# A change to a kernel

A Trainium2 kernel in Tile. Each change is traced through the code before it is run; then its result is given, and at the end why.

## The inputs

From the reference program:

~~~python
kernel_name = 'mk_xattn_ffn_d1_seqx_r2_5da952'
~~~

The reference program's inputs, by name, type and shape:

~~~text
x: float32 [16, 512, 512]
ctx_2048: float32 [16, 512, 1024]
mask_BxS2_if0: int32 [16, 512]
L0_xattn_W_in: float32 [512, 512]
L0_xattn_b_in: float32 [512]
L0_xattn_g_res: float32 [512]
L0_xattn_g_init: float32 [1024]
L0_ffn_W_r: float32 [512, 512]
L0_ffn_W_k: float32 [512, 512]
L0_ffn_W_v: float32 [512, 512]
L0_ffn_mu_r: float32 [512]
L0_ffn_mu_k: float32 [512]
~~~

## The kernel

This version passes the check below.

~~~python
import math
from contextlib import ExitStack
import numpy as np
import concourse.bass as bass
import concourse.tile as tile
from concourse import mybir
from concourse._compat import with_exitstack
F32 = mybir.dt.float32
F32R = mybir.dt.float32r
F16 = mybir.dt.float16
BF16 = mybir.dt.bfloat16
I32 = mybir.dt.int32
AF = mybir.ActivationFunctionType
ALU = mybir.AluOpType
AX = mybir.AxisListType
PSUM = bass.MemoryType.PSUM
DRAM = bass.MemoryType.DRAM
P = 128
ENGINES = ("tensor", "vector", "scalar", "gpsimd", "sync")
T = 512
D = 512
DG = 1024
NJ = 4
NC = 4
EPSILON = 0.001
BCOEF = float(np.exp(np.float32(-EPSILON)))
ADEC = -math.expm1(-EPSILON)
class InOrder:
    def __init__(self, tc):
        for name in ENGINES:
            setattr(self, name, InOrderEngine(tc, getattr(tc.nc, name)))
class InOrderEngine:
    def __init__(self, tc, engine):
        self._tc, self._engine = tc, engine
    def __getattr__(self, name):
        op = getattr(self._engine, name)
        def issue(*args, **kwargs):
            return self._tc.keep_in_program_order(op(*args, **kwargs))
        return issue
@with_exitstack
def block_kernel(
    ctx: ExitStack,
    tc: tile.TileContext,
    x: bass.AP,
    xT: bass.AP,
    cx: bass.AP,
    mask: bass.AP,
    winT: bass.AP,
    brow: bass.AP,
    ginit: bass.AP,
    wrT: bass.AP,
    wkT: bass.AP,
    wvT: bass.AP,
    cols_d: bass.AP,
    consts_d: bass.AP,
    tri_d: bass.AP,
    out: bass.AP,
):
    nc = InOrder(tc)
    NB = x.shape[0]
    cpool = ctx.enter_context(tc.tile_pool(name="cpool", bufs=1))
    wpool = ctx.enter_context(tc.tile_pool(name="wpool", bufs=1))
    xpool = ctx.enter_context(tc.tile_pool(name="xpool", bufs=3))
    rpool = ctx.enter_context(tc.tile_pool(name="rpool", bufs=2))
    apool = ctx.enter_context(tc.tile_pool(name="apool", bufs=4))
    gpool = ctx.enter_context(tc.tile_pool(name="gpool", bufs=5))
    hpool = ctx.enter_context(tc.tile_pool(name="hpool", bufs=4))
    tpool = ctx.enter_context(tc.tile_pool(name="tpool", bufs=2))
    spool = ctx.enter_context(tc.tile_pool(name="spool", bufs=3))
    dpool = ctx.enter_context(tc.tile_pool(name="dpool", bufs=3, space=DRAM))
    ps_mm = ctx.enter_context(tc.tile_pool(name="ps_mm", bufs=3, space=PSUM))
    ps_tr = ctx.enter_context(tc.tile_pool(name="ps_tr", bufs=4, space=PSUM))
    ps_c = ctx.enter_context(tc.tile_pool(name="ps_c", bufs=1, space=PSUM))
    x_of, raw_of, xh_of, mv_of, rs_of, s_of, cx_of, sq_of = ({} for _ in range(8))
    pc_of, pa_of, pk_of, pr_of, pw_of, tr_of, pm_of = ({} for _ in range(7))
    r2_of, y_of, pv_of, m_of, kr_of, ka_of, sg_of = ({} for _ in range(7))
    def load_raw(b):
        raw_of[b] = []
        for h in range(2):
            t = rpool.tile([P, 2, T], F32, tag="raw", name=f"raw{b}_{h}")
            nc.sync.dma_start(
                t, xT[b].rearrange("(p cc) t -> p cc t", cc=NC)[:, 2 * h : 2 * h + 2]
            )
            raw_of[b].append(t)
    def load_x(b):
        t = xpool.tile([P, NJ, D], F32, tag="x", name=f"x{b}")
        nc.sync.dma_start(t, x[b].rearrange("(p j) d -> p j d", j=NJ))
        x_of[b] = t
    def load_ctx(b, j):
        t = gpool.tile([P, DG], F32, tag="cx", name=f"cx{b}_{j}")
        nc.sync.dma_start(t, cx[b].rearrange("(p j) d -> p j d", j=NJ)[:, j])
        cx_of[(b, j)] = t
    tri = cpool.tile([P, P], F16, name="tri")
    ones = cpool.tile([P, P], F16, name="ones")
    consts = cpool.tile([P, 3, P], F32, name="consts")
    iota, scan_m, ident = consts[:, 0], consts[:, 1], consts[:, 2]
    b_bc = cpool.tile([P, D], F32, name="b_bc")
    g_bc = cpool.tile([P, D], F32, name="g_bc")
    cols = cpool.tile([P, 3, NC], F32, name="cols")
    g_c, mu = cols[:, 0], cols[:, 1:3]
    om = cpool.tile([P, 2, NC], F32, name="om")
    msk = cpool.tile([P, NC, NB], I32, name="msk")
    mhalf = cpool.tile([P, NJ], F32, name="mhalf")
    plug = cpool.tile([P, NB, NJ], I32, name="plug")
    wh, wl, wstage = {}, {}, {}
    def load_w(nm, src, tag):
        wstage[nm] = []
        for h in range(2):
            t = hpool.tile([P, 2, D], F32, tag=tag, name=f"ws{nm}{h}")
            for g in range(2):
                nc.sync.dma_start(t[:, g], src[:, 2 * h + g])
            wstage[nm] += [t[:, 0], t[:, 1]]
        wh[nm] = wpool.tile([P, NC, D], F32R, name=f"wh{nm}")
        wl[nm] = wpool.tile([P, NC, D], F32R, name=f"wl{nm}")
    def hi_w(nm, c):
        nc.scalar.copy(wh[nm][:, c], wstage[nm][c])
    def lo_w(nm, c, eng):
        eng.tensor_tensor(
            wl[nm][:, c], wstage[nm][c], wh[nm][:, c].bitcast(F32), ALU.subtract
        )
    def prep_wa_mean():
        gm = tpool.tile([P, NC, P], F32, tag="pv", name="gm")
        nc.vector.tensor_scalar(
            gm, g_c.unsqueeze(2).broadcast_to([P, NC, P]), 1.0 / D, None, ALU.mult
        )
        pm = ps_mm.tile([P, D], F32, tag="mm", name="pm")
        for c in range(NC):
            nc.tensor.matmul(
                pm, gm[:, c], wstage["a"][c], start=(c == 0), stop=(c == NC - 1)
            )
        pm_of["a"] = pm
    def prep_wa(c):
        w = wstage["a"][c]
        nc.vector.scalar_tensor_tensor(
            w, w, g_c[:, c : c + 1], pm_of["a"], ALU.mult, ALU.subtract
        )
        hi_w("a", c)
    hj = cpool.tile([P, 2, NC, NB], F32, name="hj")
    ohj = cpool.tile([P, NC, NB, NJ], F16, name="ohj")
    lh_of, cp_of = [], {}
    def limbs():
        lm = tpool.tile([P, NC, 3, NB], I32, tag="pv", name="lm")
        nc.vector.tensor_scalar(lm[:, :, 0], msk, 2047, None, ALU.bitwise_and)
        nc.vector.tensor_scalar(
            lm[:, :, 1], msk, 11, 2047, ALU.arith_shift_right, ALU.bitwise_and
        )
        nc.vector.tensor_scalar(lm[:, :, 2], msk, 22, None, ALU.arith_shift_right)
        lh = tpool.tile([P, NC, 3, NB], F16, tag="kr", name="lh")
        nc.vector.tensor_copy(lh, lm)
        pc = ps_c.tile([P, NC, 3, NB], F32, tag="c", name="pcum")
        for c in range(NC):
            for k in range(c + 1):
                nc.tensor.matmul(
                    pc[:, c], tri if k == c else ones, lh[:, k], start=(k == 0), stop=(k == c)
                )
        lh_of.append(pc)
    def boundaries():
        pc = lh_of.pop()
        cum = tpool.tile([P, 3, NC, NB], I32, tag="kr", name="cum")
        for w in range(3):
            nc.vector.tensor_copy(cum[:, w], pc[:, :, w])
        for w, sh in ((1, 11), (2, 22)):
            nc.vector.tensor_scalar(cum[:, w], cum[:, w], sh, None, ALU.logical_shift_left)
        neg = tpool.tile([P, NC, NB], I32, tag="sg", name="neg")
        v = cum[:, 0]
        nc.vector.memset(neg, -1)
        for t in (cum[:, 1], cum[:, 2], msk, neg):
            nc.gpsimd.tensor_tensor(v, v, t, ALU.add)
        nc.vector.tensor_scalar(neg, v, 31, T, ALU.arith_shift_right, ALU.bitwise_and)
        nc.gpsimd.tensor_tensor(v, v, neg, ALU.add)
        nc.vector.tensor_scalar(cum[:, 1], v, 2, None, ALU.arith_shift_right)
        nc.vector.tensor_scalar(cum[:, 2], v, 3, None, ALU.bitwise_and)
        nc.vector.tensor_copy(hj, cum[:, 1:3])
        nc.vector.tensor_tensor(
            ohj,
            hj[:, 1].unsqueeze(3).broadcast_to([P, NC, NB, NJ]),
            iota[:, 0:NJ].unsqueeze(1).unsqueeze(1).broadcast_to([P, NC, NB, NJ]),
            ALU.is_equal,
        )
    def make_plug(b0, n, eng):
        cp = ps_c.tile([P, n * (NJ + 1)], F32, tag="c", name=f"cp{b0}")
        cnt = cp[:, : n * NJ].rearrange("p (b j) -> p b j", j=NJ)
        pb = cp[:, n * NJ :]
        for b in range(b0, b0 + n):
            ohp = tpool.tile([P, NC, P], F16, tag="pv", name=f"ohp{b}")
            eng.tensor_tensor(
                ohp,
                hj[:, 0, :, b].unsqueeze(2).broadcast_to([P, NC, P]),
                iota.unsqueeze(1).broadcast_to([P, NC, P]),
                ALU.is_equal,
            )
            for c in range(NC):
                nc.tensor.matmul(
                    cnt[:, b - b0], ohp[:, c], ohj[:, c, b], start=(c == 0), stop=(c == NC - 1)
                )
        cp_of[b0] = cnt, pb
    def end_plug(b0, n):
        cnt, pb = cp_of.pop(b0)
        bm = spool.tile([P, n, NJ], F16, tag="bm", name=f"bm{b0}", bufs=1)
        nc.vector.tensor_scalar(bm, cnt, 1.0, None, ALU.min)
        for j in range(1, NJ):
            nc.vector.tensor_tensor(bm[:, :, j], bm[:, :, j], bm[:, :, j - 1], ALU.add)
        nc.tensor.matmul(pb, tri, bm[:, :, NJ - 1], start=True, stop=True)
        pf = spool.tile([P, n, NJ], F32, tag="pf", name=f"pf{b0}", bufs=1)
        nc.vector.tensor_tensor(pf, bm, pb.unsqueeze(2).broadcast_to([P, n, NJ]), ALU.add)
        nc.vector.tensor_scalar(pf, pf, -1.0, 0.0, ALU.add, ALU.max)
        nc.vector.tensor_copy(plug[:, b0 : b0 + n], pf)
    def x_hi(b, c, tag="xh"):
        pool = apool if tag == "xh" else hpool
        t = pool.tile([P, 2, T], F32R, tag=tag, name=f"xh{b}_{c}")
        nc.scalar.copy(t[:, 0], raw_of[b][c // 2][:, c % 2])
        xh_of[b, c] = t
    def x_lo(b, c, eng):
        t = xh_of[b, c]
        eng.tensor_tensor(
            t[:, 1], raw_of[b][c // 2][:, c % 2], t[:, 0].bitcast(F32), ALU.subtract
        )
    def stat1(b, j):
        if j == 0:
            mv_of[b] = (
                spool.tile([P, NJ, 6], F32, tag="st", name=f"st{b}"),
                spool.tile([P, NJ, 2], F32, tag="mv", name=f"mv{b}"),
            )
        st, mv = mv_of[b]
        nc.vector.bn_stats(st[:, j], x_of[b][:, j])
        nc.vector.bn_aggr(mv[:, j], st[:, j])
    def stat1_act(b):
        sm = spool.tile([P, NJ, 2], F32, tag="st", name=f"sm{b}")
        mv_of[b] = sm, spool.tile([P, NJ, 2], F32, tag="mv", name=f"mv{b}")
        for j in range(NJ):
            jk = tpool.tile([P, D], BF16, tag="junk", name=f"jm{b}_{j}", bufs=1)
            nc.scalar.activation(jk, x_of[b][:, j], AF.Copy, accum_out=sm[:, j, 0:1])
        nc.vector.tensor_scalar(sm[:, :, 1], sm[:, :, 0], -1.0 / D, None, ALU.mult)
        for j in range(NJ):
            jk = tpool.tile([P, D], BF16, tag="junk", name=f"jv{b}_{j}", bufs=1)
            nc.scalar.activation(
                jk, x_of[b][:, j], AF.Square, bias=sm[:, j, 1:2], accum_out=sm[:, j, 0:1]
            )
        nc.vector.tensor_scalar(mv_of[b][1][:, :, 1], sm[:, :, 0], 1.0 / D, None, ALU.mult)
    def stat1_end(b, dma=True):
        _, mv = mv_of.pop(b)
        rs = spool.tile([P, NJ], F32, tag="rs", name=f"rs{b}")
        nc.vector.tensor_scalar(rs, mv[:, :, 1], 1.0 + 1e-5, 1e-10, ALU.mult, ALU.add)
        nc.gpsimd.tensor_tensor(rs, rs, mhalf, ALU.pow)
        rs_of[b] = rs
        if dma:
            nc.gpsimd.dma_start(
                x_of[b], b_bc.unsqueeze(1).broadcast_to([P, NJ, D]), accum_op=ALU.add
            )
    def add_b(b, j, eng):
        eng.tensor_tensor(x_of[b][:, j], x_of[b][:, j], b_bc, ALU.add)
    def sq(b, j):
        if j == 0:
            sq_of[b] = spool.tile([P, NJ], F32, tag="sq", name=f"sq{b}")
        jk = tpool.tile([P, DG], BF16, tag="junk", name=f"jk{b}_{j}", bufs=1)
        nc.scalar.activation(jk, cx_of[b, j], AF.Square, accum_out=sq_of[b][:, j : j + 1])
    def sq_end(b):
        nc.vector.tensor_scalar(sq_of[b], sq_of[b], 1.0 / DG, 1e-5, ALU.mult, ALU.add)
        nc.gpsimd.tensor_tensor(sq_of[b], sq_of[b], mhalf, ALU.pow)
    def scan_u(b, j):
        u = cx_of[b, j][:, :D]
        nc.vector.scalar_tensor_tensor(
            u, u, sq_of[b][:, j : j + 1], g_bc, ALU.mult, ALU.mult
        )
    def scan_u2(b, j):
        u = cx_of[b, j][:, :D]
        nc.scalar.activation(u, u, AF.Copy, scale=sq_of[b][:, j : j + 1])
        nc.gpsimd.tensor_tensor(u, u, g_bc, ALU.mult)
    def scan_c(b, j):
        u = cx_of[b, j][:, :D]
        nc.vector.scalar_tensor_tensor(
            u, cx_of[b, j - 1][:, :D], ADEC, u, ALU.mult, ALU.add
        )
    def scan_mm(b):
        pc = ps_c.tile([P, D], F32, tag="c", name=f"pc{b}")
        nc.tensor.matmul(pc, scan_m, cx_of[b, NJ - 1][:, :D], start=True, stop=True)
        pc_of[b] = pc
        s_of[b] = dpool.tile([T, D], F32, tag="dr", name=f"dr{b}")
    def scan_s(b, j):
        u = cx_of[b, j][:, :D]
        nc.vector.scalar_tensor_tensor(u, pc_of[b], ADEC ** (j + 1), u, ALU.mult, ALU.add)
        nc.sync.dma_start(s_of[b].rearrange("(p j) d -> p j d", j=NJ)[:, j], u)
    def mm3(ps, lh, rh):
        n = 0
        for q, w in ((0, 0), (0, 1), (1, 0)):
            for c in range(NC):
                nc.tensor.matmul(
                    ps, lh(c, q, w), rh(c, q, w), start=(n == 0), stop=(n == 3 * NC - 1)
                )
                n += 1
    W2 = lambda nm, w: (wh, wl)[w][nm]
    def a_mm(b, j, pool=None):
        pool, tag = pool or (ps_mm, "mm")
        ps = pool.tile([P, D], F32, tag=tag, name=f"pa{b}_{j}")
        sl = slice(j * P, (j + 1) * P)
        mm3(ps, lambda c, q, w: xh_of[b, c][:, q, sl], lambda c, q, w: W2("a", w)[:, c])
        pa_of[b, j] = ps
    def a_mm4(b, banks):
        pss = []
        for j, (pool, tag) in enumerate(banks):
            pa_of[b, j] = pool.tile([P, D], F32, tag=tag, name=f"pa{b}_{j}")
            pss.append(pa_of[b, j])
        for n, (q, w) in enumerate(((0, 0), (0, 1), (1, 0))):
            for j in range(NJ):
                for c in range(NC):
                    nc.tensor.matmul(
                        pss[j],
                        xh_of[b, c][:, q, j * P : (j + 1) * P],
                        W2("a", w)[:, c],
                        start=(n == 0 and c == 0),
                        stop=(n == 2 and c == NC - 1),
                    )
    def a_end(b, j):
        xt = x_of[b][:, j]
        nc.vector.scalar_tensor_tensor(
            xt, pa_of.pop((b, j)), rs_of[b][:, j : j + 1], xt, ALU.mult, ALU.add
        )
    def gather(b, j):
        nc.gpsimd.indirect_dma_start(
            out=x_of[b][:, j],
            out_offset=None,
            in_=s_of[b],
            in_offset=bass.IndirectOffsetOnAxis(ap=plug[:, b, j : j + 1], axis=0),
            compute_op=ALU.add,
        )
    def stat2(b, j):
        st = spool.tile([P, 6], F32, tag="st2", name=f"st2{b}_{j}", bufs=4)
        mv = spool.tile([P, 2], F32, tag="mv2", name=f"mv2{b}_{j}", bufs=4)
        r = spool.tile([P, 2], F32, tag="r2", name=f"r2{b}_{j}", bufs=4)
        nc.vector.bn_stats(st, x_of[b][:, j])
        nc.vector.bn_aggr(mv, st)
        nc.vector.tensor_scalar(r[:, 0:1], mv[:, 1:2], 1e-5, None, ALU.add)
        nc.gpsimd.tensor_tensor(r[:, 0:1], r[:, 0:1], mhalf[:, 0:1], ALU.pow)
        r2_of[b, j] = (mv, r)
    def bias2(b, j):
        mv, r = r2_of[b, j]
        nc.vector.scalar_tensor_tensor(
            r[:, 1:2], mv[:, 0:1], -1.0, r[:, 0:1], ALU.mult, ALU.mult
        )
    def norm2(b, j):
        mv, r = r2_of.pop((b, j))
        y = tpool.tile([P, D], F32, tag="y", name=f"y{b}_{j}")
        nc.scalar.activation(
            y, x_of[b][:, j], AF.Identity, scale=r[:, 0:1], bias=r[:, 1:2]
        )
        y_of[b, j] = y
    def transp(b, j):
        if j == 0:
            tr_of[b] = [
                ps_tr.tile([P, T], F32, tag="tr", name=f"tr{b}_{c}") for c in range(NC)
            ]
        y = y_of.pop((b, j))
        for c in range(NC):
            nc.tensor.transpose(
                tr_of[b][c][:, j * P : (j + 1) * P], y[:, c * P : (c + 1) * P], ident
            )
    def mix_prev(b, w, c):
        pt, o = tr_of[b][c], om[:, w, c : c + 1]
        pv = tpool.tile([P, T], F32, tag="pv", name=f"pv{b}_{w}_{c}")
        nc.vector.memset(pv[:, 0:1], 0.0)
        nc.scalar.activation(pv[:, P:], pt[:, : T - P], AF.Copy, scale=o)
        nc.scalar.activation(pv[:, 1:P], pt[:, T - P : T - 1], AF.Copy, scale=o)
        pv_of[b, w, c] = pv
    def mix(b, w, c):
        pv = pv_of[b, w, c]
        nc.vector.scalar_tensor_tensor(
            pv, tr_of[b][c], mu[:, w, c : c + 1], pv, ALU.mult, ALU.add
        )
    def mix_hi(b, w, c):
        pv = pv_of[b, w, c]
        t = hpool.tile([P, 2, T], F32R, tag=f"m{w}", name=f"m{b}_{w}_{c}")
        nc.scalar.copy(t[:, 0], pv)
        m_of[b, w, c] = t
    def mix_lo(b, w, c):
        t = m_of[b, w, c]
        nc.vector.tensor_tensor(
            t[:, 1], pv_of.pop((b, w, c)), t[:, 0].bitcast(F32), ALU.subtract
        )
    def k_mm(b, d):
        ps = ps_mm.tile([P, T], F32, tag="mm", name=f"pk{b}_{d}")
        sl = slice(d * P, (d + 1) * P)
        mm3(ps, lambda c, q, w: W2("k", w)[:, c, sl], lambda c, q, w: m_of[b, 1, c][:, q])
        pk_of[b, d] = ps
    def k_relu(b, d):
        kr = tpool.tile([P, T], F32, tag="kr", name=f"kr{b}_{d}")
        nc.scalar.activation(kr, pk_of[b, d], AF.Relu)
        kr_of[b, d] = kr
    def k_sq(b, d):
        kr = kr_of[b, d]
        nc.vector.scalar_tensor_tensor(kr, pk_of.pop((b, d)), 0.0, kr, ALU.max, ALU.mult)
    def k_hi(b, d):
        kr = kr_of[b, d]
        t = hpool.tile([P, 2, T], F32R, tag="ka", name=f"ka{b}_{d}")
        nc.scalar.copy(t[:, 0], kr)
        ka_of[b, d] = t
    def k_lo(b, d, eng):
        t = ka_of[b, d]
        eng.tensor_tensor(t[:, 1], kr_of.pop((b, d)), t[:, 0].bitcast(F32), ALU.subtract)
    def r_mm(b, j):
        ps = ps_mm.tile([P, D], F32, tag="mm", name=f"pr{b}_{j}")
        sl = slice(j * P, (j + 1) * P)
        mm3(ps, lambda c, q, w: m_of[b, 0, c][:, q, sl], lambda c, q, w: W2("r", w)[:, c])
        pr_of[b, j] = ps
    def r_sig(b, j):
        sg = tpool.tile([P, D], F32, tag="sg", name=f"sg{b}_{j}")
        nc.scalar.activation(sg, pr_of.pop((b, j)), AF.Sigmoid)
        sg_of[b, j] = sg
    def v_mm(b, j):
        ps = ps_mm.tile([P, D], F32, tag="mm", name=f"pw{b}_{j}")
        sl = slice(j * P, (j + 1) * P)
        mm3(ps, lambda c, q, w: ka_of[b, c][:, q, sl], lambda c, q, w: W2("v", w)[:, c])
        pw_of[b, j] = ps
    def v_end(b, j):
        sg = sg_of.pop((b, j))
        nc.vector.tensor_tensor(sg, pw_of.pop((b, j)), sg, ALU.mult)
        nc.gpsimd.tensor_tensor(x_of[b][:, j], x_of[b][:, j], sg, ALU.add)
    def store(b, j0, j1):
        nc.sync.dma_start(
            out[b].rearrange("(p j) d -> p j d", j=NJ)[:, j0:j1], x_of[b][:, j0:j1]
        )
    def heat(n):
        ps = ps_tr.tile([P, D], F32, tag="tr", name=f"heat{n}")
        for _ in range(n):
            nc.tensor.matmul(ps, ones, hot, start=True, stop=True)
    DVE, POOL = nc.vector, nc.gpsimd
    nc.vector.memset(mhalf, -0.5)
    nc.vector.memset(ones, 1.0)
    hot = tpool.tile([P, D], F16, tag="y", name="hot")
    nc.vector.memset(hot, 0.0)
    warm = spool.tile([P, NJ], F32, tag="sq", name="warm")
    nc.scalar.activation(warm, mhalf, AF.Sigmoid)
    wsrc = {
        "a": winT.rearrange("(p cc) e -> p cc e", cc=NC),
        "k": wkT.rearrange("(cc p) e -> p cc e", p=P),
        "r": wrT.rearrange("(cc p) e -> p cc e", p=P),
        "v": wvT.rearrange("(cc p) e -> p cc e", p=P),
    }
    NA = min(3, NB)
    J = range(NJ)
    MM, TR, CC = (ps_mm, "mm"), (ps_tr, "tr"), (ps_c, "c")
    nc.scalar.dma_start(cols, cols_d)
    load_w("a", wsrc["a"], "ka")
    nc.scalar.dma_start(msk, mask)
    nc.scalar.dma_start(tri, tri_d)
    load_raw(0)
    nc.scalar.dma_start(consts, consts_d)
    for j in J:
        load_ctx(0, j)
    load_x(0)
    nc.scalar.dma_start(g_bc, ginit[0:D].partition_broadcast(P))
    nc.scalar.dma_start(b_bc, brow.partition_broadcast(P))
    load_raw(1)
    load_x(1)
    nc.vector.tensor_scalar(om, mu, -1.0, 1.0, ALU.mult, ALU.add)
    heat(9)
    limbs()
    prep_wa_mean()
    boundaries()
    for c in range(NC):
        x_hi(0, c)
        x_lo(0, c, POOL)
    for c in range(NC):
        prep_wa(c)
        if c:
            lo_w("a", c - 1, DVE)
    lo_w("a", 3, DVE)
    a_mm4(0, (MM, MM, MM, TR))
    nc.vector.tensor_scalar(g_bc, g_bc, BCOEF, None, ALU.mult)
    for j in J:
        sq(0, j)
    sq_end(0)
    for j in J:
        stat1(0, j)
        if j == 1:
            make_plug(0, min(4, NB), DVE)
    stat1_end(0, dma=False)
    for j in J:
        add_b(0, j, POOL)
    for j in J:
        scan_u(0, j)
        if j:
            scan_c(0, j)
    load_raw(2)
    for c in range(NC):
        x_hi(1, c, "m1")
        x_lo(1, c, DVE if c % 2 else POOL)
    for j in J:
        a_end(0, j)
    end_plug(0, min(4, NB))
    a_mm(1, 0, TR)
    scan_mm(0)
    for j in J:
        scan_s(0, j)
    for j in J:
        load_ctx(1, j)
    load_w("k", wsrc["k"], "ka")
    load_x(2)
    stat1_act(1)
    for j in J:
        gather(0, j)
    a_mm(1, 1, TR)
    a_mm(1, 2, TR)
    a_mm(1, 3, MM)
    stat1_end(1, dma=False)
    for c in range(NC):
        x_hi(2, c)
        x_lo(2, c, DVE if c % 2 else POOL)
    for j in J:
        add_b(1, j, DVE)
        a_end(1, j)
    a_mm(2, 0, MM)
    a_mm(2, 1, MM)
    for j in J:
        stat2(0, j)
        if j:
            bias2(0, j - 1)
            norm2(0, j - 1)
        if j == 2:
            transp(0, 0)
            transp(0, 1)
    a_mm(2, 2, MM)
    bias2(0, 3)
    norm2(0, 3)
    transp(0, 2)
    transp(0, 3)
    a_mm(2, 3, CC)
    load_w("r", wsrc["r"], "ka")
    for c in range(NC):
        hi_w("k", c)
        lo_w("k", c, POOL)
    mix_prev(0, 1, 0)
    mix(0, 1, 0)
    for c in range(NC):
        if c < 3:
            mix_prev(0, 1, c + 1)
        mix_hi(0, 1, c)
        mix_lo(0, 1, c)
        if c < 3:
            mix(0, 1, c + 1)
    for j in J:
        sq(1, j)
    sq_end(1)
    stat1_act(2)
    stat1_end(2, dma=False)
    for j in J:
        add_b(2, j, DVE)
        a_end(2, j)
    for j in J:
        scan_u2(1, j)
        if j:
            scan_c(1, j)
    load_raw(3)
    load_w("v", wsrc["v"], "ka")
    for nm in "rv":
        for c in range(NC):
            hi_w(nm, c)
            lo_w(nm, c, POOL)
    mix_prev(0, 0, 0)
    R_AT, V_AT = (8, 9, 11, 13), (10, 12, 14, 15)
    for i in range(NB):
        n1, n2, n3 = i + 1 < NB, i + 2 < NB, i + 3 < NB
        xa = n1 and i >= 2
        late = (4, 2)[i] if i < 2 else 0
        for s in range(16):
            if s < 4:
                if xa:
                    a_mm(i + 1, s)
            elif s < 8:
                k_mm(i, s - 4)
            elif s in R_AT:
                r_mm(i, R_AT.index(s))
            else:
                v_mm(i, V_AT.index(s))
            if s == 0 and i:
                v_end(i - 1, 3)
                store(i - 1, 2, 4)
                if n2:
                    load_x(i + 2)
            if xa and 1 <= s <= 4:
                a_end(i + 1, s - 1)
                gather(i + 1, s - 1)
            if s == 4 and i == 0 and n1:
                scan_mm(1)
                for j in J:
                    scan_s(1, j)
                for j in J:
                    if n2:
                        load_ctx(2, j)
            if i < 2 and n1 and s == 5:
                for j in J:
                    gather(i + 1, j)
            if s < 4:
                mix(i, 0, s)
                mix_hi(i, 0, s)
                if s < 3:
                    mix_prev(i, 0, s + 1)
                mix_lo(i, 0, s)
            if 5 <= s <= 8:
                k_relu(i, s - 5)
                k_sq(i, s - 5)
                k_hi(i, s - 5)
                k_lo(i, s - 5, DVE)
            o = 0 if xa else 3
            if n1 and 3 + o <= s <= 7 + o:
                if s > 3 + o:
                    bias2(i + 1, s - 4 - o)
                if s < 7 + o:
                    stat2(i + 1, s - 3 - o)
            o = 0 if xa else 2
            if n1 and s in (6 + o, 7 + o):
                norm2(i + 1, s - 6 - o)
            if n1 and s == 8 + o:
                transp(i + 1, 0)
                transp(i + 1, 1)
                norm2(i + 1, 2)
            if n1 and s == 9 + o:
                norm2(i + 1, 3)
            if n1 and s == 10 + o:
                transp(i + 1, 2)
                transp(i + 1, 3)
            if n2 and 3 <= s - late <= 6:
                sq(i + 2, s - late - 3)
                if s - late == 6:
                    sq_end(i + 2)
            if s - 1 in R_AT:
                r_sig(i, R_AT.index(s - 1))
            if s - 1 in V_AT:
                v_end(i, V_AT.index(s - 1))
            if n2 and i and s in (4, 7, 9):
                for j in {4: (0,), 7: (1, 2), 9: (3,)}[s]:
                    stat1(i + 2, j)
                if s == 9:
                    stat1_end(i + 2)
            t = s - late
            if n2 and t in (7, 8):
                scan_u2(i + 2, 2 * t - 14)
                scan_u2(i + 2, 2 * t - 13)
            if n2 and t in (8, 9):
                for j in ((1,), (2, 3))[t - 8]:
                    scan_c(i + 2, j)
            if n2 and t == 10:
                scan_mm(i + 2)
            if n2 and t in (10, 11):
                scan_s(i + 2, 2 * t - 20)
                scan_s(i + 2, 2 * t - 19)
                if t == 11 and n3:
                    for j in J:
                        load_ctx(i + 3, j)
            if n2 and i and 10 <= s <= 13:
                x_hi(i + 2, s - 10)
                x_lo(i + 2, s - 10, POOL)
                if s == 13 and n3:
                    load_raw(i + 3)
            if s == 14:
                store(i, 0, 2)
            o = 11 if xa else 12
            if n1 and o <= s <= o + 3:
                c = s - o
                if c == 0:
                    mix_prev(i + 1, 1, 0)
                    mix(i + 1, 1, 0)
                if c < 3:
                    mix_prev(i + 1, 1, c + 1)
                mix_hi(i + 1, 1, c)
                mix_lo(i + 1, 1, c)
                if c < 3:
                    mix(i + 1, 1, c + 1)
            if n1 and s == 15:
                mix_prev(i + 1, 0, 0)
            if s == 13 and i in (1, 4, 7):
                b0 = 4 * (i // 3 + 1)
                if b0 < NB:
                    make_plug(b0, min(4, NB - b0), DVE)
                    end_plug(b0, min(4, NB - b0))
    v_end(NB - 1, 3)
    store(NB - 1, 2, 4)
def prepare(inputs):
    A = {k: np.asarray(v) for k, v in inputs.items()}
    x = A["x"]
    NB = x.shape[0]
    c32 = np.ascontiguousarray
    q = np.arange(P)
    dlt = q[None, :] - q[:, None] - 1
    with np.errstate(under="ignore"):
        sc = np.where(dlt >= 0, np.exp(math.log(ADEC) * 4.0 * np.maximum(dlt, 0)), 0.0)
    return {
        "x": c32(x),
        "xT": c32(x.reshape(NB, P, NJ, D).transpose(0, 3, 2, 1)).reshape(NB, D, T),
        "cx": c32(A["ctx_2048"]),
        "mask": c32(A["mask_BxS2_if0"].reshape(NB, NC, P).transpose(2, 1, 0)),
        "winT": c32(A["L0_xattn_W_in"].T),
        "brow": c32(A["L0_xattn_b_in"]),
        "ginit": c32(A["L0_xattn_g_init"]),
        "wrT": c32(A["L0_ffn_W_r"].T),
        "wkT": c32(A["L0_ffn_W_k"].T),
        "wvT": c32(A["L0_ffn_W_v"].T),
        "cols_d": c32(
            np.stack(
                [
                    A["L0_xattn_g_res"].reshape(P, NC),
                    A["L0_ffn_mu_r"].reshape(NC, P).T,
                    A["L0_ffn_mu_k"].reshape(NC, P).T,
                ],
                axis=1,
            )
        ),
        "consts_d": np.stack(
            [np.tile(q.astype(np.float32), (P, 1)), sc.astype(np.float32), np.eye(P, dtype=np.float32)],
            axis=1,
        ),
        "tri_d": (q[:, None] < q[None, :]).astype(np.float16),
    }
def kernel(**inputs):
    import concourse.bacc as bacc
    from concourse.bass_utils import run_bass_kernel_spmd
    arrays = prepare(inputs)
    nc = bacc.Bacc("TRN2", target_bir_lowering=False, num_devices=1)
    args = {
        k: nc.dram_tensor(k, v.shape, mybir.dt.from_np(v.dtype), kind="ExternalInput").ap()
        for k, v in arrays.items()
    }
    o = nc.dram_tensor("out", arrays["x"].shape, F32, kind="ExternalOutput").ap()
    with tile.TileContext(nc) as tc:
        block_kernel(tc, **args, out=o)
    r = run_bass_kernel_spmd(nc, [arrays], core_ids=[0])
    return r.results[0]["out"]
~~~

## The check

Each version is built for the chip and then run in the instruction-level simulator with its race detector on. The run must end, and the outputs must be finite and agree with the reference within bounds. A version can fail by a data race, a semaphore race, a deadlock, NaN or inf, wrong values, a read of memory that it has not written, or a refusal by the build. The simulator fills memory that was never written with NaN and refuses most reads of bytes that still belong to an earlier tile. Tile gives a tile its slot at its first write; tiles of one tag take their slots in the order in which the code first writes them, while other ready work may be reordered; a deadlock over slots is found when the kernel is built. The race detector takes semaphore waits and drains, with what follows from them, as order. Queue order serves between TensorE's matmuls and transposes, except in the row-tile case below; on another engine it does not order a compute instruction's write after an earlier compute instruction's read, whatever the distance. It also counts as data races, when nothing orders them, two engines on one PSUM bank and 32-partition quadrant, reads included; two matmuls from different row tiles of one tiling mode into one bank and quadrant; and two Pool instructions in which different Q7 cores both read or both write the same 16 partitions, the cores being counted from each operand's start partition. A wait on an engine's compute instruction covers its earlier compute instructions. Most reads of SBUF or PSUM bytes last written under another tensor's name are refused, padding included.

## Change 1, to the kernel above

~~~diff
--- before.py
+++ after.py
@@ -118,17 +118,16 @@
         eng.tensor_tensor(
             wl[nm][:, c], wstage[nm][c], wh[nm][:, c].bitcast(F32), ALU.subtract
         )
-    def prep_wa_mean():
-        gm = tpool.tile([P, NC, P], F32, tag="pv", name="gm")
+    def mean_g():
+        pm_of["g"] = tpool.tile([P, NC, P], F32, tag="pv", name="gm")
         nc.vector.tensor_scalar(
-            gm, g_c.unsqueeze(2).broadcast_to([P, NC, P]), 1.0 / D, None, ALU.mult
-        )
-        pm = ps_mm.tile([P, D], F32, tag="mm", name="pm")
-        for c in range(NC):
-            nc.tensor.matmul(
-                pm, gm[:, c], wstage["a"][c], start=(c == 0), stop=(c == NC - 1)
-            )
-        pm_of["a"] = pm
+            pm_of["g"], g_c.unsqueeze(2).broadcast_to([P, NC, P]), 1.0 / D, None, ALU.mult
+        )
+        pm_of["a"] = ps_mm.tile([P, D], F32, tag="mm", name="pm")
+    def mean_w(c):
+        nc.tensor.matmul(
+            pm_of["a"], pm_of["g"][:, c], wstage["a"][c], start=(c == 0), stop=(c == NC - 1)
+        )
     def prep_wa(c):
         w = wstage["a"][c]
         nc.vector.scalar_tensor_tensor(
@@ -231,12 +230,14 @@
             jk = tpool.tile([P, D], BF16, tag="junk", name=f"jm{b}_{j}", bufs=1)
             nc.scalar.activation(jk, x_of[b][:, j], AF.Copy, accum_out=sm[:, j, 0:1])
         nc.vector.tensor_scalar(sm[:, :, 1], sm[:, :, 0], -1.0 / D, None, ALU.mult)
+    def stat1_act2(b):
+        sm, mv = mv_of[b]
         for j in range(NJ):
             jk = tpool.tile([P, D], BF16, tag="junk", name=f"jv{b}_{j}", bufs=1)
             nc.scalar.activation(
                 jk, x_of[b][:, j], AF.Square, bias=sm[:, j, 1:2], accum_out=sm[:, j, 0:1]
             )
-        nc.vector.tensor_scalar(mv_of[b][1][:, :, 1], sm[:, :, 0], 1.0 / D, None, ALU.mult)
+        nc.vector.tensor_scalar(mv[:, :, 1], sm[:, :, 0], 1.0 / D, None, ALU.mult)
     def stat1_end(b, dma=True):
         _, mv = mv_of.pop(b)
         rs = spool.tile([P, NJ], F32, tag="rs", name=f"rs{b}")
@@ -244,9 +245,11 @@
         nc.gpsimd.tensor_tensor(rs, rs, mhalf, ALU.pow)
         rs_of[b] = rs
         if dma:
-            nc.gpsimd.dma_start(
-                x_of[b], b_bc.unsqueeze(1).broadcast_to([P, NJ, D]), accum_op=ALU.add
-            )
+            add_b_dma(b)
+    def add_b_dma(b):
+        nc.gpsimd.dma_start(
+            x_of[b], b_bc.unsqueeze(1).broadcast_to([P, NJ, D]), accum_op=ALU.add
+        )
     def add_b(b, j, eng):
         eng.tensor_tensor(x_of[b][:, j], x_of[b][:, j], b_bc, ALU.add)
     def sq(b, j):
@@ -257,6 +260,10 @@
     def sq_end(b):
         nc.vector.tensor_scalar(sq_of[b], sq_of[b], 1.0 / DG, 1e-5, ALU.mult, ALU.add)
         nc.gpsimd.tensor_tensor(sq_of[b], sq_of[b], mhalf, ALU.pow)
+    def sq_end1(b, j):
+        r = sq_of[b][:, j : j + 1]
+        nc.vector.tensor_scalar(r, r, 1.0 / DG, 1e-5, ALU.mult, ALU.add)
+        nc.gpsimd.tensor_tensor(r, r, mhalf[:, 0:1], ALU.pow)
     def scan_u(b, j):
         u = cx_of[b, j][:, :D]
         nc.vector.scalar_tensor_tensor(
@@ -295,21 +302,19 @@
         sl = slice(j * P, (j + 1) * P)
         mm3(ps, lambda c, q, w: xh_of[b, c][:, q, sl], lambda c, q, w: W2("a", w)[:, c])
         pa_of[b, j] = ps
-    def a_mm4(b, banks):
-        pss = []
-        for j, (pool, tag) in enumerate(banks):
+    def a_pass(b, js, n, banks=()):
+        for j, (pool, tag) in zip(js, banks):
             pa_of[b, j] = pool.tile([P, D], F32, tag=tag, name=f"pa{b}_{j}")
-            pss.append(pa_of[b, j])
-        for n, (q, w) in enumerate(((0, 0), (0, 1), (1, 0))):
-            for j in range(NJ):
-                for c in range(NC):
-                    nc.tensor.matmul(
-                        pss[j],
-                        xh_of[b, c][:, q, j * P : (j + 1) * P],
-                        W2("a", w)[:, c],
-                        start=(n == 0 and c == 0),
-                        stop=(n == 2 and c == NC - 1),
-                    )
+        q, w = ((0, 0), (0, 1), (1, 0))[n]
+        for c in range(NC):
+            for j in js:
+                nc.tensor.matmul(
+                    pa_of[b, j],
+                    xh_of[b, c][:, q, j * P : (j + 1) * P],
+                    W2("a", w)[:, c],
+                    start=(n == 0 and c == 0),
+                    stop=(n == 2 and c == NC - 1),
+                )
     def a_end(b, j):
         xt = x_of[b][:, j]
         nc.vector.scalar_tensor_tensor(
@@ -438,93 +443,97 @@
     NA = min(3, NB)
     J = range(NJ)
     MM, TR, CC = (ps_mm, "mm"), (ps_tr, "tr"), (ps_c, "c")
-    nc.scalar.dma_start(cols, cols_d)
+    nc.sync.dma_start(cols, cols_d)
+    nc.scalar.dma_start(msk, mask)
     load_w("a", wsrc["a"], "ka")
-    nc.scalar.dma_start(msk, mask)
     nc.scalar.dma_start(tri, tri_d)
     load_raw(0)
     nc.scalar.dma_start(consts, consts_d)
     for j in J:
         load_ctx(0, j)
+    nc.scalar.dma_start(g_bc, ginit[0:D].partition_broadcast(P))
+    load_raw(1)
     load_x(0)
-    nc.scalar.dma_start(g_bc, ginit[0:D].partition_broadcast(P))
-    nc.scalar.dma_start(b_bc, brow.partition_broadcast(P))
-    load_raw(1)
     load_x(1)
+    nc.sync.dma_start(b_bc, brow.partition_broadcast(P))
+    load_raw(2)
+    heat(3)
+    mean_g()
     nc.vector.tensor_scalar(om, mu, -1.0, 1.0, ALU.mult, ALU.add)
-    heat(9)
+    mean_w(0)
+    mean_w(1)
     limbs()
-    prep_wa_mean()
+    mean_w(2)
+    mean_w(3)
     boundaries()
     for c in range(NC):
         x_hi(0, c)
         x_lo(0, c, POOL)
     for c in range(NC):
         prep_wa(c)
-        if c:
-            lo_w("a", c - 1, DVE)
-    lo_w("a", 3, DVE)
-    a_mm4(0, (MM, MM, MM, TR))
+    for c in range(NC):
+        lo_w("a", c, DVE)
+    a_pass(0, J, 0, (MM, MM, MM, TR))
+    make_plug(0, 1, DVE)
+    a_pass(0, J, 1)
+    end_plug(0, 1)
+    a_pass(0, J, 2)
     nc.vector.tensor_scalar(g_bc, g_bc, BCOEF, None, ALU.mult)
     for j in J:
         sq(0, j)
-    sq_end(0)
-    for j in J:
-        stat1(0, j)
-        if j == 1:
-            make_plug(0, min(4, NB), DVE)
-    stat1_end(0, dma=False)
-    for j in J:
-        add_b(0, j, POOL)
-    for j in J:
+        sq_end1(0, j)
         scan_u(0, j)
         if j:
             scan_c(0, j)
-    load_raw(2)
     for c in range(NC):
         x_hi(1, c, "m1")
-        x_lo(1, c, DVE if c % 2 else POOL)
-    for j in J:
+        x_lo(1, c, POOL)
+    a_pass(1, (0, 1), 0, (TR, TR))
+    a_pass(1, (0, 1), 1)
+    for j in J:
+        stat1(0, j)
+    stat1_end(0, dma=False)
+    scan_mm(0)
+    a_pass(1, (0, 1), 2)
+    for j in J:
+        scan_s(0, j)
+    stat1_act(1)
+    stat1_act2(1)
+    stat1_end(1, dma=False)
+    for j in J:
+        add_b(0, j, POOL)
         a_end(0, j)
-    end_plug(0, min(4, NB))
-    a_mm(1, 0, TR)
-    scan_mm(0)
-    for j in J:
-        scan_s(0, j)
-    for j in J:
-        load_ctx(1, j)
     load_w("k", wsrc["k"], "ka")
-    load_x(2)
-    stat1_act(1)
     for j in J:
         gather(0, j)
-    a_mm(1, 1, TR)
     a_mm(1, 2, TR)
     a_mm(1, 3, MM)
-    stat1_end(1, dma=False)
     for c in range(NC):
         x_hi(2, c)
-        x_lo(2, c, DVE if c % 2 else POOL)
-    for j in J:
-        add_b(1, j, DVE)
+        x_lo(2, c, DVE if c < 2 else POOL)
+    for j in J:
+        load_ctx(1, j)
+    load_x(2)
+    load_w("r", wsrc["r"], "ka")
+    for j in J[:3]:
         a_end(1, j)
     a_mm(2, 0, MM)
-    a_mm(2, 1, MM)
     for j in J:
         stat2(0, j)
         if j:
             bias2(0, j - 1)
             norm2(0, j - 1)
         if j == 2:
+            a_mm(2, 1, MM)
             transp(0, 0)
             transp(0, 1)
+    a_end(1, 3)
     a_mm(2, 2, MM)
     bias2(0, 3)
     norm2(0, 3)
     transp(0, 2)
     transp(0, 3)
     a_mm(2, 3, CC)
-    load_w("r", wsrc["r"], "ka")
     for c in range(NC):
         hi_w("k", c)
         lo_w("k", c, POOL)
@@ -541,26 +550,21 @@
         sq(1, j)
     sq_end(1)
     stat1_act(2)
+    stat1_act2(2)
     stat1_end(2, dma=False)
     for j in J:
-        add_b(2, j, DVE)
         a_end(2, j)
-    for j in J:
-        scan_u2(1, j)
-        if j:
-            scan_c(1, j)
     load_raw(3)
     load_w("v", wsrc["v"], "ka")
-    for nm in "rv":
-        for c in range(NC):
-            hi_w(nm, c)
-            lo_w(nm, c, POOL)
+    for c in range(NC):
+        hi_w("r", c)
+        lo_w("r", c, POOL)
     mix_prev(0, 0, 0)
+    SCAN = {1: -6, 2: 12, 3: 24}
     R_AT, V_AT = (8, 9, 11, 13), (10, 12, 14, 15)
     for i in range(NB):
         n1, n2, n3 = i + 1 < NB, i + 2 < NB, i + 3 < NB
         xa = n1 and i >= 2
-        late = (4, 2)[i] if i < 2 else 0
         for s in range(16):
             if s < 4:
                 if xa:
@@ -578,15 +582,15 @@
                     load_x(i + 2)
             if xa and 1 <= s <= 4:
                 a_end(i + 1, s - 1)
-                gather(i + 1, s - 1)
-            if s == 4 and i == 0 and n1:
-                scan_mm(1)
-                for j in J:
-                    scan_s(1, j)
-                for j in J:
-                    if n2:
-                        load_ctx(2, j)
-            if i < 2 and n1 and s == 5:
+            g = 4 if i == 2 else 1
+            if xa and g <= s <= g + 3:
+                gather(i + 1, s - g)
+            if i == 0 and s == 4:
+                for c in range(NC):
+                    hi_w("v", c)
+                    lo_w("v", c, POOL)
+            if i < 2 and n1 and s == (6, 8)[i]:
+                add_b_dma(i + 1)
                 for j in J:
                     gather(i + 1, j)
             if s < 4:
@@ -600,13 +604,13 @@
                 k_sq(i, s - 5)
                 k_hi(i, s - 5)
                 k_lo(i, s - 5, DVE)
-            o = 0 if xa else 3
+            o = (4, 6, 2)[i] if i < 3 else 0
             if n1 and 3 + o <= s <= 7 + o:
                 if s > 3 + o:
                     bias2(i + 1, s - 4 - o)
                 if s < 7 + o:
                     stat2(i + 1, s - 3 - o)
-            o = 0 if xa else 2
+            o = (2, 4, 2)[i] if i < 3 else 0
             if n1 and s in (6 + o, 7 + o):
                 norm2(i + 1, s - 6 - o)
             if n1 and s == 8 + o:
@@ -618,10 +622,6 @@
             if n1 and s == 10 + o:
                 transp(i + 1, 2)
                 transp(i + 1, 3)
-            if n2 and 3 <= s - late <= 6:
-                sq(i + 2, s - late - 3)
-                if s - late == 6:
-                    sq_end(i + 2)
             if s - 1 in R_AT:
                 r_sig(i, R_AT.index(s - 1))
             if s - 1 in V_AT:
@@ -631,21 +631,26 @@
                     stat1(i + 2, j)
                 if s == 9:
                     stat1_end(i + 2)
-            t = s - late
-            if n2 and t in (7, 8):
-                scan_u2(i + 2, 2 * t - 14)
-                scan_u2(i + 2, 2 * t - 13)
-            if n2 and t in (8, 9):
-                for j in ((1,), (2, 3))[t - 8]:
-                    scan_c(i + 2, j)
-            if n2 and t == 10:
-                scan_mm(i + 2)
-            if n2 and t in (10, 11):
-                scan_s(i + 2, 2 * t - 20)
-                scan_s(i + 2, 2 * t - 19)
-                if t == 11 and n3:
-                    for j in J:
-                        load_ctx(i + 3, j)
+            for b in range(1, NB):
+                t = 16 * i + s - SCAN.get(b, 16 * (b - 2))
+                if 3 <= t <= 6 and b > 1:
+                    sq(b, t - 3)
+                    if t == 6:
+                        sq_end(b)
+                if t in (7, 8):
+                    scan_u2(b, 2 * t - 14)
+                    scan_u2(b, 2 * t - 13)
+                if t in (8, 9):
+                    for j in ((1,), (2, 3))[t - 8]:
+                        scan_c(b, j)
+                if t == 10:
+                    scan_mm(b)
+                if t in (10, 11):
+                    scan_s(b, 2 * t - 20)
+                    scan_s(b, 2 * t - 19)
+                    if t == 11 and b + 1 < NB:
+                        for j in J:
+                            load_ctx(b + 1, j)
             if n2 and i and 10 <= s <= 13:
                 x_hi(i + 2, s - 10)
                 x_lo(i + 2, s - 10, POOL)
~~~

### Trace

1. The hunks in order.
   - `prep_wa_mean` is split into `mean_g` and `mean_w(c)`: tag `pv`, one `ps_mm` bank.
   - `stat1_act` is split; its second half becomes `stat1_act2`: tiles `sm`, `mv`, `junk`.
   - `add_b_dma` is taken out of `stat1_end`: an accumulating DMA into `x_of[b]`.
   - `sq_end1(b, j)` is new: one column of `sq_of[b]`.
   - `a_mm4` becomes `a_pass`: a pass over chosen j, banks passed on the first pass.
   - Prologue: DMA queues and order change, `heat(3)`, per-column scan for batch 0, `make_plug(0, 1, DVE)` and `end_plug(0, 1)` instead of `min(4, NB)`, batch 1 in part by `a_pass` into two `tr` banks, `a_end(1, 3)` later, `add_b` gone for batches 1 and 2.
   - Before the loop: `scan_u2(1, ...)` gone, only "r" weights prepared, `SCAN` table added.
   - Main loop: "v" weights at i=0 s=4, `add_b_dma` with gathers at s=6 and s=8, new offsets `g` and `o`, a scan schedule over `b`.

2. Mean: `gm` is written in full by `mean_g` before `mean_w(0)`. The four matmuls use c = 0..3, start at 0 and stop at 3, with the `limbs` matmuls between them. Those go to the `c` bank, another bank, so a `first_mm` there clears nothing of `pm`. Tag `pv` has two slots: `gm`, `lm`, then `ohp0` in the slot of one of them; their last readers, `mean_w(3)` and `tensor_copy(lh, lm)`, are written earlier. Closed.

3. `a_pass(0, J, 0, (MM, MM, MM, TR))`: four matmuls per pass and j, three passes. In pass 0 each bank starts at c=0 and each j has its own bank, so interleaving j within c leaves each group alone. Stop comes at n=2, c=3. `zip(js, banks)` makes no tiles on later passes. The `mm` slots: `pm`, `pa0_0`, `pa0_1`, and `pa0_2` in the slot of `pm`, last read by `prep_wa(3)`, which comes before. Closed.

4. `tr` slots: heat, pa0_3, pa1_0, pa1_1, then pa1_2 in heat's slot. The four `tr0` tiles need pa0_3, pa1_0, pa1_1 and pa1_2 read out. `a_end(0, 3)` and `a_end(1, 0..2)` all stand before `transp(0, 0)`. For `mm`: pa1_3, pa2_0, pa2_1, then pa2_2 in the slot of pa1_3; `a_end(1, 3)` stands before `a_mm(2, 2)`. No cycle. The `c` tag runs pcum, cp0, pc0, pa2_3, pc1: `a_end(2, 3)` stands before `scan_mm(1)`. Closed.

5. Sync queue: does `load_raw(1)` or `load_raw(2)` block something needed to free the slots? Tag `raw` has two slots, two tiles per batch. `load_raw(1)` waits for `x_hi(0)` and `x_lo(0)`, which need `load_raw(0)` only. `load_raw(2)` waits for `x_lo(1)` on Pool, behind `sq_end1(0, j)`, which needs `cx0` and `msk` data, all sent earlier. `load_x(0)` and `b_bc` stand in front of `load_raw(2)`. No cycle.

6. `hpool` tag `ka`, four slots: "a" takes two, "k" two, "r" the "a" slots, "v" the "k" slots after `lo_w("k", ...)`. `ka0_0` and `ka0_1` take the "r" slots, read out before the loop. `ka0_2` and `ka0_3` take the "v" slots; `hi_w("v", c)` and `lo_w("v", c, POOL)` run at s=4 and `k_hi` starts at s=5. `v_mm` first reads `wh["v"]` at s=10. Closed.

7. `stat1_act2(b)` takes `mv_of[b]`, set by `stat1_act(b)`; the bias column `sm[:, j, 1:2]` is written by the `tensor_scalar` before it. `mv[:, :, 1]` is the only part `stat1_end` reads. `sq_end1(0, j)` reads the column that `sq(0, j)` has just written, and `scan_u(0, j)` uses that column only. `g_bc` is scaled before. Closed.

8. Scan schedule, t = 16·i + s − SCAN.
   - b=1 (−6): t=7 at i=0 s=1, t=10 at s=4, t=11 at s=5. `sq(1)` and `sq_end(1)` are in the prologue. `load_ctx(2)` follows at s=5.
   - b=2 (12): `sq` from step 15, scan at 22 and 23, that is i=1 s=6, 7. The gathers for 2 are at i=1 s=8, after.
   - b=3 (24): `sq` from 27, scan_s at 34 and 35, i=2 s=2, 3. Gathers for 3 with g=4 run at i=2 s=4..7, after.
   - b=4 (32): `sq(4, 0)` at step 35, where b=3 earlier in the same loop calls `load_ctx(4)`. Scan_s ends at 43; gathers are at step 49 onwards.
   Every `s_of[b]` is written before its gather. Closed.

9. Stat timing: gathers for 1 at i=0 s=6, `stat2(1, 0)` at s=7 (o=4). For i=1: gathers at s=8, `stat2` from s=9. `norm2` at s=8, 9 for i=0 follows the `bias2` calls at s=8, 9. For i=2: gather(3, 0) at s=4, `stat2` from s=5. `add_b_dma` stands after `a_end` of the same batch and before the gathers; Tile tracks the overlap on `x_of`, so the accumulates are made to wait on each other. Closed.

10. `plug`: who writes `plug[:, b]` for each b? The only writer is `nc.vector.tensor_copy(plug[:, b0 : b0 + n], pf)` in `end_plug(b0, n)`. With `end_plug(0, 1)` it writes `plug[:, 0:1]` only. The later calls stand under `if s == 13 and i in (1, 4, 7)` with `b0 = 4 * (i // 3 + 1)`: i=1 gives 4, i=4 gives 8, i=7 gives 12. The diff does not touch those lines. Is there another call for b = 1, 2, 3? In the whole changed text `make_plug` appears for (0, 1) and for b0 = 4, 8, 12. So columns 1, 2 and 3 of `plug` have no writer.

11. Are those columns read? NB is at least 4, since `load_raw(3)` is unconditional and indexes `xT[3]`. At i=0, s=6, `n1` is true: `gather(1, j)` uses `ap=plug[:, b, j : j + 1]` with b=1. `plug` is a `cpool` tile with no memset, so these four int32 columns hold the simulator's fill. The DMA reads offsets nobody wrote; taken as row numbers of a 512-row `s_of[1]` the fill is also far out of range. `gather(2, j)` at i=1 s=8 and `gather(3, j)` at i=2 do the same.

12. Can anything come first? The tile gets its slot from `end_plug(0, 1)`, so the build has a first write and `gather(0, j)` is good. No slot cycle appeared in steps 4 to 6, and no new operand is illegal: `add_b_dma` is an accumulate from the Pool queue, as the Trainium skill's DMA page requires. `lo_w` and `x_lo` on Pool work in SBUF.

13. Forecast: the shrunken plug build leaves batches 1 to 3 without indices, and the first gather of batch 1 reads memory never written. This holds on every schedule, and no other fault was found. The expected failure is the unwritten read or out-of-bounds index; NaN in an output would be the alternative form.

Verdict before the run: it reads memory that it has not written, or goes out of bounds (chance of passing: 3 in 100).

### Result

The version read memory that it had not written, or went out of bounds.

~~~text
RuntimeError: Attempt to read data for sbuf tensor plug_102 (id: 15) accessed memory that's uninitialized
~~~

## Trying a fix

Steps 10 and 11 found it: `plug_102` is tile `plug`, whose columns 1 to 3 have readers and no writer. Recounting other reads before writes shows that `mix_prev(i + 1, 1, 0)` also precedes `transp(i + 1, 2)`: step 12 against 14 at i=1, 11 against 12 at i=2.

~~~diff
--- before.py
+++ after.py
@@ -507,4 +507,6 @@
     for j in J:
         gather(0, j)
+    make_plug(1, min(3, NB - 1), DVE)
+    end_plug(1, min(3, NB - 1))
     a_mm(1, 2, TR)
     a_mm(1, 3, MM)
@@ -659,7 +661,9 @@
             if s == 14:
                 store(i, 0, 2)
-            o = 11 if xa else 12
-            if n1 and o <= s <= o + 3:
-                c = s - o
+            o = 11 if i > 2 else 12
+            cs = (s - o,) if o <= s <= o + 3 else ()
+            if i == 1:
+                cs = (2 * s - 28, 2 * s - 27) if s >= 14 else ()
+            for c in cs if n1 else ():
                 if c == 0:
                     mix_prev(i + 1, 1, 0)
~~~

Columns 1 to 3 are now written before the loop. The new `cp1` takes the `c` bank between `pc0`, read by `scan_s(0, j)`, and `pa2_3`; the `ohp` tiles rotate through `pv` behind earlier matmuls. Mixing starts at step 12 for i=2, and runs in pairs at 14 and 15 for i=1, after all transposes. The remaining risk is another fault hidden behind the first, or a slot cycle overlooked in the new order. Chance of passing: 87 in 100.

The patched version passed the check.

The run confirms that the two hunks together pass; the patched version was not run on a chip. It cures the fault: each gather now finds its index column written. No run tested the mixing hunk alone, so it is not proven. It gives up earlier mixing for batches 2 and 3. By the code, `make_plug(1, ...)` and `end_plug(1, ...)` could also stand in the loop at i=0, at the start of s=6: there `scan_s(1, j)` has read out the `c` bank, no `pv` tile still waits for a reader, and the gathers follow. That placement was not run.

## Why change 1 failed

The rule comes from the check: memory must be written before it is read, and `plug` has no memset. Before the change, `end_plug(0, min(4, NB))` wrote all four columns ahead of the gathers.

A chip would be harmed too (not run): by the code, leftover SBUF words would become row numbers for batches 1 to 3.

The trace in hindsight. The forecast was right; step 10 decided it. The result settles that doubt alone.

False words:
- Step 5: "which need `load_raw(0)` only". In Pool program order `x_lo(0)` also stands behind the adds of `boundaries`, which need `msk` and `tri`.
- Step 9: "`add_b_dma` stands after `a_end` of the same batch". This holds for batches 1 and 2; from batch 3 on, `stat1_end(i + 2)` issues it earlier.

Missed: the trace never compared the new transpose steps with the untouched offset of the mixing block, so it overlooked the read before write at i=1 and i=2. The patched version moves the mixing there. No run showed that fault by itself.

Step 11's "far out of range" is a guess.

To carry over. When a change shrinks a call that fills part of an index table, list every column the later gathers read and find its writer. When producers get new offsets, compare them with each consumer's untouched offset.
